# A change to a kernel

A Trainium2 kernel in raw Bass. Each change is traced through the code before it is run; then its result is given, and at the end why.

## The inputs

From the reference program:

~~~python
kernel_name = 'mk_prb_d2_jaxref_r8_09b2d6'
~~~

The reference program's inputs, by name, type and shape:

~~~text
L0_attn_x: float32 [8, 512, 128]
L0_attn_norm_w: float32 [128]
L0_attn_Wq: float32 [128, 128]
L0_attn_Wk: float32 [128, 128]
L0_attn_Wv: float32 [128, 128]
L0_attn_Wqf: float32 [8, 16]
L0_attn_Wkf: float32 [8, 16]
L0_attn_Wout: float32 [256, 128]
L0_ffn_w1_w: float32 [512, 128]
L0_ffn_w1_s: float32 [512]
L0_ffn_w2_w: float32 [512, 128]
L0_ffn_w2_s: float32 [512]
L0_ffn_h1_w: float32 [512, 512]
L0_ffn_h1_s: float32 [512]
L0_ffn_h2_w: float32 [512, 512]
L0_ffn_h2_s: float32 [512]
L0_ffn_w3_w: float32 [128, 512]
L0_ffn_w3_s: float32 [128]
L1_attn_Wq: float32 [128, 128]
L1_attn_bq: float32 [128]
L1_attn_Wk: float32 [128, 128]
L1_attn_bk: float32 [128]
L1_attn_Wv: float32 [128, 128]
L1_attn_bv: float32 [128]
L1_attn_Wo: float32 [128, 128]
L1_attn_bo: float32 [128]
L1_attn_ln_gamma: float32 [128]
L1_attn_ln_beta: float32 [128]
L1_ffn_Wg: float32 [8, 128]
L1_ffn_W1: float32 [8, 128, 512]
L1_ffn_b1: float32 [8, 512]
L1_ffn_W2: float32 [8, 512, 128]
L1_ffn_b2: float32 [8, 128]
~~~

## The kernel

This version passes the check below. Parts that the changes do not touch are left out, as marked.

~~~python
from contextlib import ExitStack
import math
import concourse.bass as bass
from concourse import mybir
F32 = mybir.dt.float32
F32R = mybir.dt.float32r
BF16 = mybir.dt.bfloat16
I32 = mybir.dt.int32
U32 = mybir.dt.uint32
ALU = mybir.AluOpType
ACT = mybir.ActivationFunctionType
AX_X = mybir.AxisListType.X
P = 128
NB, T = 8, 512
FIRST, LAST = 0, NB - 1
NT = T // P
H, D = 16, 8
G, HG = 4, 4
ROWS = 32
FC = 4
E = 8
WIN = 64
WQ = P + WIN
LIN, CAUSAL, SLIDE = range(3)
# ... lines 25 to 35 left out
SENT, PLACED = 3 * 16, HG * 16
SETUP_LOADS, FIRST_LOADS, GATE_LOADS, HIDDEN_LOADS, LATER_LOADS, EXPERT_LOADS = 5, 4, 6, 2, 17, 2
ROUTING = 6
K2 = 2
ROW = P + 2
STRIDE = NB * T + P
TILES = NB * T // P + E - 1
AFTER = E * STRIDE
REGION = AFTER + P * E
NOWHERE = 1 << 16
XB, OB, WB = 8, 4, 4
# ... lines 47 to 50 left out
GROUP = 10
PAIRS = G * GROUP
LIN_UNITS, CMAX_UNITS, CAUSAL_UNITS = tri_units("lin"), tri_units("cmax"), tri_units("causal")
SMAX_UNITS, SLIDE_UNITS = slide_units("smax"), slide_units("slide")
HALF = PAIRS // 2
# ... lines 56 to 64 left out
    return 8 if before else 0
def turned_by(d):
    return {AHEAD + HALF + 2: 0, AHEAD + PAIRS + 2: 1}.get(d)
# ... lines 68 to 73 stand in the diff
        n = a % PAIRS
        if a < PAIRS:
# ... lines 76 to 82 stand in the diff
            a += 1
        units += ["third_layer"] if d == third_at(before) else []
        units += [(SMAX_UNITS if kind == "smax" else CMAX_UNITS)[n]]
        units += ["prefix"] if d == 5 and before else []
# ... lines 87 to 93 left out
    units = []
# ... lines 95 to 106 left out
def dense_order(this, after):
    units = ["h1_0"] if after else []
# ... lines 109 to 115 left out
    units += ["h2_1"] if after else []
    units += ["h2_2"] if after else []
    units += ["hT2", "k2", "q2", "xnT2", "v2", "logits"] if this else []
# ... lines 119 to 125 stand in the diff
        return [CAUSAL_UNITS[n]] + ([f"rows{CAUSAL}_{CAUSAL_TURN[n]}"] if n in CAUSAL_TURN else [])
    for n in range(PAIRS):
# ... lines 128 to 136 stand in the diff
TIMES = {"opening": 1, "first": 1, "steady": NB - 2, "last": 1, "tail": 1}
BANKS = 7
def units_of(before, this, after):
# ... lines 140 to 143 left out
def places_of(units):
    at, done, place = 0, [0] * BANKS, {}
# ... lines 146 to 148 left out
        place[unit] = at % BANKS, done[at % BANKS]
# ... lines 150 to 172 left out
def build(nc, dram, out):
    with ExitStack() as ctx:
        def sb(name, shape, dt=F32, where=ctx):
            return where.enter_context(nc.sbuf_tensor(name, shape, dt))
        def pb(name, shape=(P, 512)):
# ... lines 178 to 191 left out
        earlier = sb("earlier_s", [P, E * E])
# ... lines 193 to 201 left out
        mrow_c, mrow_s = [sb(f"mrow_c{n}", [H * NT // 2, P], F32R) for n in range(2)], sb("mrow_s", [H * NT, P], F32R)
# ... lines 203 to 207 left out
        lg, lgs, ex, exs, gates, rank = (sb(n, [P, NT, E]) for n in ("lg", "lgs", "ex", "exs", "gates", "rank"))
        above, equal = (hrow[:, n:n + 2, :].rearrange("p a (b e) -> p (a b) e", e=E * E) for n in (0, 2))
        m1, gsum, rsum = (sb(n, [P, NT]) for n in ("m1", "gsum", "rsum"))
        gatesT = sb("gatesT_s", [P, T])
        picks, place = sb("picks", [P, NT + 1, K2 * E], BF16), sb("place", [P, NT, K2 * E])
# ... lines 213 to 219 stand in the diff
        with ExitStack() as early:
            Q1, QM, K1 = sb("Q1", [P, G, T], F32R, early), sb("QM", [P, G, T], F32R, early), sb("K1", [P, H, T], F32R, early)
# ... lines 222 to 229 left out
        late = h1T[:, :, :].rearrange("p c t -> p (c t)")
# ... lines 231 to 241 left out
        scratch = {n: nc.dram_tensor(f"slots_of_{n}", (H, ROWS, T), F32, kind="Internal").ap() for n in ("q1", "k1", "qm1", "q2", "k2")}
        sorted_rows = nc.dram_tensor("sorted_rows", (K2 * REGION, ROW), F32, kind="Internal").ap()
        counts = {
# ... lines 245 to 250 left out
            "sent_q1": SENT, "sent_k1": SENT, "sent_qm1": SENT, "sent_q2": SENT, "sent_k2": SENT,
            "slots_q1": 16, "slots_k1": PLACED, "slots_qm1": 16, "slots_q2": 16, "slots_k2": PLACED, "placed_c": 2 * PLACED, "placed_s": PLACED,
            "masked0": H // 2, "masked1": H // 2, "masked2": H // 2, "slide_edge": H // 2, "slide_middle": H // 2,
# ... lines 254 to 260 stand in the diff
            counts[f"tile_loaded{n}"] = 0
        for n in range(OB):
# ... lines 263 to 265 left out
        S = {name: ctx.enter_context(nc.semaphore(name)) for name in counts}
        def due(name, sequence, count):
            (b, ahead), each = sequence, counts[name]
            return b * each + (ahead * each + count)
        def in_bank(run, unit):
            part, b = run
# ... lines 272 to 277 left out
        def full_sem(run, unit):
            return S[f"full{PLACE[run[0]][unit][0]}"]
        def taken_sem(run, unit):
            return S[f"taken{PLACE[run[0]][unit][0]}"]
        def full_at(run, unit):
            return in_bank(run, unit) + 1
        def taken_at(run, unit):
            return in_bank(run, unit) + 1
        def bank_of(run, unit):
            return bank[PLACE[run[0]][unit][0]]
# ... lines 288 to 302 left out
        def _(sp):
# ... lines 304 to 325 left out
            for dst, src in later_loads:
                sp.dma_start(dst, src).then_inc(S["later_weights"], 16)
            sp.wait_ge(S["cleared"], 1)
            sp.dma_start(b2[0:E, :], dram["b2"]).then_inc(S["later_weights"], 16)
            assert len(later_loads) + 1 == LATER_LOADS
            def set_keys(name, cleared, parts, sem):
                sp.wait_ge(S[cleared], parts)
                for i in range(HG):
                    row = ROWS * i + 3 * D
                    sp.dma_start(slots_to[name][row:row + D, i:H:HG, :].bitcast(F32), scratch[name].rearrange("(g i) r t -> i r g t", i=HG)[i][3 * D:4 * D])\
                        .then_inc(S[sem], 16)
            def send(name, part, slots):
# ... lines 338 to 351 stand in the diff
                send(name, halves[0], (0, 2) if name in ("k1", "k2") else (0, 1))
                sp.wait_ge(taken_sem(run, name), taken_at(run, name))
                send(name, halves[1], (1,) if name in ("k1", "k2") else (2,))
            def fetch_sent(sequence, name):
                sp.wait_ge(S[f"sent_{name}"], due(f"sent_{name}", sequence, SENT))
                fetch(name)
            def place_max(run, unit, mrow, to, sem):
                sp.wait_ge(taken_sem(run, unit), taken_at(run, unit))
                n = mrow.shape[0] // HG
                for i in range(HG):
                    row = ROWS * i + 3 * D
                    sp.dma_start(to[row:row + 1, :, :].rearrange("p g (n t) -> p (g n) t", t=P).bitcast(F32),
                                 mrow[n * i:n * (i + 1), :].bitcast(F32)).then_inc(S[sem], 16)
# ... lines 365 to 367 left out
            def store(run, result_of):
                sp.wait_ge(taken_sem(run, "mixed_causal"), taken_at(run, "mixed_causal"))
                sp.dma_start(out_v[result_of], y[:, :, :]).then_inc(S["stored"], 16)
# ... lines 371 to 375 left out
            def body(run, before, this, after):
                part, b = run
# ... lines 378 to 388 left out
                if after:
                    if this:
                        sp.wait_ge(taken_sem(run, SLIDE_UNITS[-1]), taken_at(run, SLIDE_UNITS[-1]))
                    fetch_sent((b, 1), "k1")
                    fetch_sent((b, 1), "qm1")
                    fetch_sent((b, 1), "q1")
                if this:
# ... lines 396 to 406 stand in the diff
                sp.dma_start(W2[:, :, :, :].rearrange("p e c n -> p (e c) n"), dram["W2"].rearrange("e (c p) n -> p (e c) n", p=P))\
                    .then_inc(S["expert_weights"], 16)
            def load_tiles():
                sp.wait_ge(S["lists_ready"], 1)
                sp.wait_ge(S["rows_sent"], due("rows_sent", (LAST, 0), NT * K2 * 16))
# ... lines 412 to 417 stand in the diff
                    sp.dma_start(tile_rows[:, i % XB, :], sorted_rows[bass.ds(row, P), :]).then_inc(S[f"tile_loaded{i % XB}"], 16)
            set_keys("k1", "keys1_cleared", 2, "slots_set")
# ... lines 420 to 430 left out
            sp.wait_ge(S["stored"], 16 * NB)
            for n in range(OB):
                sp.wait_ge(S[f"tile_added{n}"], 16 * len(range(n, K2 * TILES, OB)))
        @block.tensor
        def _(pe):
# ... lines 436 to 467 left out
            def slide_max(run, n):
                h, parts = n // 2, []
                for j in (2 * (n % 2), 2 * (n % 2) + 1):
                    first = 0 if j == 0 else P * j - WIN
                    parts.append((WQ * (j % 2), q_part(Q1, h, P * j, P), K1[:, h, first:P * (j + 1)]))
                scores_into(run, SMAX_UNITS[n], parts)
            def causal_max(run, n):
                def part(h, j, at):
# ... lines 476 to 483 left out
            def tri_scores(run, units, keys, buf, n):
                def part(h, j, at):
# ... lines 486 to 526 left out
            def turn_causal_max(run, half):
                turn_max(run, f"causal_max{half}", mx_c[:, half, :], CMAX_UNITS[HALF * (half + 1) - 1])
# ... lines 529 to 555 left out
            def prefix(run, now):
# ... lines 557 to 564 left out
                mm.then_inc(full_sem(run, "prefix"), 1)
# ... lines 566 to 568 left out
            def pairs_stage(run, before):
                _, b = run
# ... lines 571 to 577 left out
                def beside_causal(n):
# ... lines 579 to 586 left out
                    if n == 21:
                        turn_attn(run, LIN)
                    if before and n in CAUSAL_WEIGH:
# ... lines 590 to 596 stand in the diff
                a = 0
                for d, (kind, n) in enumerate(maxima(before)):
                    while a < scores_by(before, d):
                        linear(a) if a < PAIRS else beside_causal(a - PAIRS)
# ... lines 601 to 607 left out
                    if (kind, n) == ("cmax", 0):
                        pe.wait_ge(S["slots_k2"], due("slots_k2", previous, PLACED))
                        pe.wait_ge(S["slots_q2"], due("slots_q2", previous, 16))
# ... lines 611 to 620 left out
            def slide_stage(run, before, this, after):
                _, b = run
# ... lines 623 to 662 left out
            def dense_stage(run, this, after):
                _, b = run
# ... lines 665 to 712 left out
                    project_rows(run, "logits", xnT, wgT[:, :], E)
                if after:
                    dense(run, "h2_3", h2T, hidden_b, 3)
# ... lines 716 to 723 stand in the diff
                    if n in CAUSAL_WEIGH:
                        weigh(previous, CAUSAL, CAUSAL_WEIGH[n], (SLIDE, previous))
                    if n in CAUSAL_TURN:
                        turn_heads(run, previous, CAUSAL, CAUSAL_TURN[n])
                for n in range(PAIRS):
# ... lines 729 to 742 stand in the diff
                turn_heads(run, previous, CAUSAL, 3)
                turn_attn(run, CAUSAL)
                mix_causal(run)
            def tile_turn(i):
                pe.wait_ge(S[f"tile_loaded{i % XB}"], 16 * (i // XB + 1))
                pe.transpose(tile_xT_bank(i), tile_rows[:, i % XB, 0:P], ident[:, :]).then_inc(S["tile_turned"], 1)
# ... lines 749 to 777 left out
            pe.wait_ge(S["setup_dve"], 1)
            pe.matmul(bank[BANKS - 2][:, P:2 * P], wqT, bdm, start=True, stop=True).then_inc(S["setup_pe"], 1)
# ... lines 780 to 791 stand in the diff
                pairs_stage(("steady", b), True)
                slide_stage(("steady", b), *PARTS["steady"])
                dense_stage(("steady", b), True, True)
            pairs_stage(("last", LAST), True)
# ... lines 796 to 798 left out
            for unit in UNITS["tail"][-BANKS:]:
                wait_taken(("tail", NB), unit)
            expert_tiles()
        @block.scalar
        def _(act):
            def evacuate(run, unit, to, func, scale=1.0, bias=0.0):
                act.wait_ge(full_sem(run, unit), full_at(run, unit))
# ... lines 806 to 820 left out
            def tri_unit(run, units, slot, n, func, scale, bias):
                half, u = n % 5 // 2, n % 5
# ... lines 823 to 832 left out
            def linear_stage(run, before):
                now = (run[1], 0)
                for n in range(PAIRS):
# ... lines 836 to 838 left out
                    slot = pair_slot(now, LIN, p) if n % 5 == 0 else slot_of(LIN, p)
# ... lines 840 to 845 left out
            def causal_stage(run, before):
                _, b = run
                now, previous = (b, 0), (b, -1)
                for n in range(PAIRS):
                    if before:
                        slot = pair_slot(previous, CAUSAL, n // 5, (LIN, now)) if n % 5 == 0 else slot_of(CAUSAL, n // 5)
# ... lines 852 to 856 left out
            def tail_stage(run):
                previous = (LAST, 0)
                for n in range(PAIRS):
                    slot = pair_slot(previous, CAUSAL, n // 5, (SLIDE, previous)) if n % 5 == 0 else slot_of(CAUSAL, n // 5)
                    tri_unit(run, CAUSAL_UNITS, slot, n, ACT.Exp, SCALE, 0.0)
            def slide_stage(run, before, this, after):
                _, b = run
                now, nxt, previous = (b, 0), (b, 1), (b, -1)
                other = (CAUSAL, previous) if before else (LIN, now)
                for n in range(len(SLIDE_UNITS)):
                    if this:
                        p, at = n // 4, NT * WQ * (n % 4 // 2) + 2 * WQ * (n % 2)
                        slot = pair_slot(now, SLIDE, p, other) if n % 4 == 0 else slot_of(SLIDE, p)
# ... lines 870 to 883 left out
            def dense_stage(run, this, after):
                part, b = run
# ... lines 886 to 910 left out
                    act.wait_ge(taken_sem(run, "q2"), taken_at(run, "q2"))
# ... lines 912 to 956 left out
        def _(pool):
# ... lines 958 to 968 left out
            def mask_slide(run, p):
                last_unit = SLIDE_UNITS[4 * p + 3]
                pool.wait_ge(taken_sem(run, last_unit), taken_at(run, last_unit))
                tiles = slot_of(SLIDE, p)[:, 0:2 * NT * WQ].rearrange("p (n c) -> p n c", c=WQ)
# ... lines 973 to 981 left out
            def add_input(sequence):
                pool.wait_ge(S["xn1"], due("xn1", sequence, 1))
                pool.tensor_tensor(xa[:, :, :], x_in[:, :, :], xn[:, :, :], ALU.add).then_inc(S["xa_ready"], 1)
            def fill_rows(now):
# ... lines 986 to 988 left out
                pool.tensor_copy(rows[:, :, :, 0:P], xn[:, :, :].unsqueeze(2).to_broadcast([P, NT, K2, P])).then_inc(S["rows_filled"], 1)
                pool.tensor_copy(rows[:, :, :, P + 1].bitcast(I32), token[:, :].unsqueeze(2).to_broadcast([P, NT, K2])).then_inc(S["rows_filled"], 1)
                pool.wait_ge(S["rows_filled"], due("rows_filled", now, 2))
                pool.tensor_scalar(token[:, :], token[:, :], float(T), None, ALU.add).then_inc(S["token_laps"], 1)
                pool.wait_ge(S["token_laps"], due("token_laps", now, 1))
            def send_row(now, n):
                if n == 0:
                    pool.wait_ge(S["gates_filled"], due("gates_filled", now, 1))
# ... lines 997 to 1005 stand in the diff
                if i == TILES:
                    for n in range(OB):
                        pool.wait_ge(S[f"tile_added{n}"], 16 * len(range(n, TILES, OB)))
                pool.wait_ge(S["tile_weighed"], i + 1)
                pool.indirect_dma_start(out=out.rearrange("b t d -> (b t) d"),
                                        out_offset=bass.IndirectOffsetOnAxis(ap=tile_rows[:, i % XB, P + 1:P + 2].bitcast(U32), axis=0),
                                        in_=tile_out[:, i % OB, :], in_offset=None, bounds_check=NB * T - 1, oob_is_err=False,
                                        compute_op=ALU.add).then_inc(S[f"tile_added{i % OB}"], 16)
            def body(run, before, this, after):
                _, b = run
# ... lines 1016 to 1036 left out
                pool.tensor_tensor(ex[:, :, :], euler[:, :, :], lgs[:, :, :], ALU.pow).then_inc(S["exped"], 1)
                fill_rows(now)
            def set_routing():
                pool.iota(counted[:, 0:NT], [[P, NT]], base=0, channel_multiplier=1).then_inc(S["routing_set"], 1)
# ... lines 1041 to 1047 stand in the diff
                pool.wait_ge(S["routing_set"], 3)
                pool.tensor_copy(base0[:, :], counted[:, 0:K2 * E])
                pool.tensor_copy(base[:, :], counted[:, 0:K2 * E]).then_inc(S["routing_set"], 1)
                pool.wait_ge(S["routing_set"], 4)
# ... lines 1052 to 1055 left out
                pool.memset(ones[:, :], 1.0).then_inc(S["routing_set"], 1)
                pool.wait_ge(S["routing_set"], 5)
                pool.affine_select(out=before_p[:, :], in_=ones[:, :], compare_op=ALU.is_gt, fill=0.0, base=0,
                                   pattern=[[1, P]], channel_multiplier=-1).then_inc(S["routing_set"], 1)
# ... lines 1060 to 1074 left out
            pool.memset(gatesT[:, :], 0.0).then_inc(S["cleared"], 1)
# ... lines 1076 to 1078 left out
            pool.tensor_tensor(w3T[:, :, :], w3T[:, :, :], s3.unsqueeze(1).to_broadcast([P, FC, P]), ALU.mult).then_inc(S["w3_scaled"], 1)
            send_after()
            pool.wait_ge(S["masks_ready"], 1)
            body(("first", FIRST), *PARTS["first"])
            for b in range(1, LAST):
                body(("steady", b), *PARTS["steady"])
# ... lines 1085 to 1095 stand in the diff
        def _(dve):
            def lap(name, sequence, n, ins):
                ins.then_inc(S[name], 1)
                dve.wait_ge(S[name], due(name, sequence, n))
# ... lines 1100 to 1121 left out
            def split_lo(run, sequence, name, bias=None):
                high, low = parts_of[name]
                dve.wait_ge(S[f"hi_{name}"], due(f"hi_{name}", sequence, 1))
                if bias is None:
                    ins = dve.tensor_tensor(low, bank_of(run, name)[:, :], high.bitcast(F32), ALU.subtract)
                else:
                    ins = dve.scalar_tensor_tensor(out=low, in0=bank_of(run, name)[:, :], scalar=bias, in1=high.bitcast(F32),
# ... lines 1129 to 1139 left out
            def slide_max(run, n):
                h = n // 2
                def part(j, at):
# ... lines 1143 to 1145 left out
            def causal_max(run, n):
                def part(h, j, at):
# ... lines 1148 to 1159 left out
            def negate_max(run, unit, mrow):
                dve.wait_ge(full_sem(run, unit), full_at(run, unit))
                dve.tensor_scalar(mrow[:, :], bank_of(run, unit)[0:mrow.shape[0], 0:P], -1.0, None, ALU.mult).then_inc(taken_sem(run, unit), 1)
# ... lines 1163 to 1182 left out
            def by_expert(x):
                return x.rearrange("p t (k e) -> p t k e", e=E)
            def shift_logits(run, now):
                dve.wait_ge(taken_sem(run, "logits"), taken_at(run, "logits"))
                lap("choice_laps", now, 1, dve.tensor_reduce(m1[:, :], lg[:, :, :], AX_X, ALU.max))
                dve.tensor_tensor(lgs[:, :, :], lg[:, :, :], m1[:, :].unsqueeze(2).to_broadcast([P, NT, E]), ALU.subtract).then_inc(S["shifted"], 1)
            def choose_experts(now):
# ... lines 1190 to 1192 left out
                lap("choice_laps", now, 2, dve.tensor_tensor(equal4, other, own, ALU.is_equal))
                lap("choice_laps", now, 3, dve.tensor_tensor(equal[:, :, :], equal[:, :, :], earlier[:, :].unsqueeze(1).to_broadcast([P, NT, E * E]), ALU.mult))
                lap("choice_laps", now, 4, dve.tensor_tensor(above[:, :, :], above[:, :, :], equal[:, :, :], ALU.add))
                lap("choice_laps", now, 5, dve.tensor_reduce(rank[:, :, :], above4, AX_X, ALU.add))
                for k in range(K2):
# ... lines 1198 to 1229 stand in the diff
                KE, KT, J = K2 * E, K2 * TILES, TILES - E + 2
                at = 0
                views = []
                for size in (KE, J, KT, KE * J, KE, K2 * E * E, KE, KE, KE, KT * E, KT, KT):
                    views.append(work[:, at:at + size])
                    at += size
                assert at <= WB * T
# ... lines 1237 to 1266 stand in the diff
                if i >= WB:
                    dve.wait_ge(S["tile_out_full"], i - WB + 1)
                e = dve.value_load(list_e[0:1, i:i + 1], min_val=0, max_val=E - 1)
                dve.tensor_copy(w_in[:, i % WB, :].unsqueeze(1), W1[:, bass.ds(e, 1), :])
                dve.tensor_copy(tile_b1[:, i % WB, :].unsqueeze(1), b1[:, :].rearrange("p (e c) -> p e c", c=FC)[:, bass.ds(e, 1), :])
                dve.tensor_copy(w_out[:, i % WB, :].unsqueeze(1), W2[:, :, :, :].rearrange("p e c n -> p e (c n)")[:, bass.ds(e, 1), :])\
                    .then_inc(S["tile_staged"], 1)
# ... lines 1274 to 1276 left out
            def add_mixed(run, sequence):
                dve.wait_ge(S["y_init"], due("y_init", sequence, 1))
                dve.wait_ge(full_sem(run, "mixed_causal"), full_at(run, "mixed_causal"))
                dve.tensor_tensor(y[:, :, :], bank_of(run, "mixed_causal")[:, :].rearrange("p (t n) -> p t n", n=P), y[:, :, :], ALU.add)\
                    .then_inc(taken_sem(run, "mixed_causal"), 1)
            def gate(run, c):
                dve.wait_ge(taken_sem(run, f"gate{c}"), taken_at(run, f"gate{c}"))
                dve.wait_ge(full_sem(run, f"up{c}"), full_at(run, f"up{c}"))
                dve.scalar_tensor_tensor(out=hidden_a[c], in0=bank_of(run, f"up{c}")[:, :], scalar=s2[:, c:c + 1],
                                         in1=hidden_a[c], op0=ALU.mult, op1=ALU.mult).then_inc(taken_sem(run, f"up{c}"), 1)
            def take_gates(run):
                take(run, "gatesT", gatesT[0:E, :], lambda x: x[0:E, :])
# ... lines 1289 to 1296 stand in the diff
                        divide_rows(run, now, LIN, LIN_TURN[a])
                    if a == PAIRS + 5:
                        divide_rows(run, now, LIN, 2)
                    if a == PAIRS + 15:
                        divide_rows(run, now, LIN, 3)
                    if a == PAIRS + 21:
# ... lines 1303 to 1309 stand in the diff
                a = 0
                for d, (kind, n) in enumerate(maxima(before)):
                    while a < scores_by(before, d):
                        beside_scores(a)
                        a += 1
                    if d == third_at(before):
                        dve.wait_ge(S["xa_ready"], due("xa_ready", now, 1))
                        dve.wait_ge(full_sem(run, "third_layer"), full_at(run, "third_layer"))
# ... lines 1318 to 1323 stand in the diff
                    if (kind, n) == ("cmax", 7):
                        take_gates(run)
                    if before and turned_by(d) is not None:
                        negate_max(run, f"causal_max{turned_by(d)}", mrow_c[turned_by(d)])
                while a < 2 * PAIRS:
                    beside_scores(a)
                    a += 1
            def slide_stage(run, before, this, after):
                _, b = run
# ... lines 1333 to 1364 left out
            def dense_stage(run, this, after):
                _, b = run
# ... lines 1367 to 1372 left out
                if this:
# ... lines 1374 to 1376 left out
                    dve.tensor_tensor(x1[:, :, :], bank_of(run, "mixed_first")[:, :].rearrange("p (t n) -> p t n", n=P), xs[:, :, :], ALU.add)\
                        .then_inc(taken_sem(run, "mixed_first"), 1)
                    dve.wait_ge(taken_sem(run, "mixed_first"), taken_at(run, "mixed_first"))
                    dve.sem_inc(S["x1_ready"], 1)
# ... lines 1381 to 1385 left out
                    dve.wait_ge(full_sem(run, "v2"), full_at(run, "v2"))
                    dve.tensor_tensor(V2[:, :, :, 0:D], bank_of(run, "v2")[:, :].rearrange("p (t h d) -> p t h d", t=NT, d=D),
                                      bv1[:, :].rearrange("p (h d) -> p h d", d=D).unsqueeze(1).to_broadcast([P, NT, H, D]), ALU.add)\
                        .then_inc(taken_sem(run, "v2"), 1)
                    take(run, "logits", lg[:, :, :], lambda x: x[:, 0:NT * E].rearrange("p (t e) -> p t e", e=E))
                    shift_logits(run, now)
# ... lines 1392 to 1398 stand in the diff
                def beside_scores(n):
                    if n in (18, 28, 38):
# ... lines 1401 to 1421 stand in the diff
                add_mixed(run, previous)
            first_stats((0, 0))
# ... lines 1424 to 1428 left out
            dve.tensor_tensor(bdm, bank[BANKS - 2][:, 0:P], blocks, ALU.mult).then_inc(S["setup_dve"], 1)
# ... lines 1430 to 1432 left out
            dve.memset(K1[:, 0:H // 2, :].bitcast(F32), 0.0).then_inc(S["keys1_cleared"], 1)
            slide_stage(("opening", -1), False, False, True)
            dense_stage(("opening", -1), False, True)
            dve.wait_ge(S["gate_weights"], 16 * GATE_LOADS)
            dve.wait_ge(S["cleared"], 1)
            dve.tensor_copy(causal_neg[:, T - P:T], causal_f)
            dve.tensor_scalar(slide_top[:, :], slide_f[:, WIN:P], -1.0, HUGE, ALU.is_ge, ALU.mult)
            dve.tensor_copy(slide_neg[:, :], slide_f).then_inc(S["masks_ready"], 1)
            dve.wait_ge(S["later_weights"], 16 * LATER_LOADS)
            pairs_stage(("first", FIRST), False, True)
            slide_stage(("first", FIRST), *PARTS["first"])
            dense_stage(("first", FIRST), True, True)
            for b in range(1, LAST):
                pairs_stage(("steady", b), True, True)
                slide_stage(("steady", b), *PARTS["steady"])
                dense_stage(("steady", b), True, True)
            pairs_stage(("last", LAST), True, False)
            slide_stage(("last", LAST), *PARTS["last"])
# ... lines 1451 to 1457 stand in the diff
                take_xT(i)
def lay_out(i):
# ... lines 1460 to 1497 left out
~~~

## The check

Each version is built for the chip and then run in the instruction-level simulator with its race detector on. The run must end, and the outputs must be finite and agree with the reference within bounds. A version can fail by a data race, a semaphore race, a deadlock, NaN or inf, wrong values, a read of memory that it has not written, or a refusal by the build. The simulator fills memory that was never written with NaN and refuses most reads of bytes that still belong to an earlier tile.

## Change 1, to the kernel above

~~~diff
--- before.py
+++ after.py
@@ -68,6 +68,8 @@
 LIN_WEIGH, LIN_TURN = {16: 0, 26: 1, 36: 2}, {23: 0, 33: 1}
 CAUSAL_WEIGH, CAUSAL_TURN = {16: 0, 26: 1, 36: 2}, {23: 0, 33: 1}
 SLIDE_WEIGH, SLIDE_TURN = {12: 0, 20: 1, 30: 2}, {17: 0, 25: 1}
+def turned_at(before):
+    return 31 if before else 0
 def pairs_order(before):
     units, a = [], 0
     def score(a):
@@ -76,7 +78,7 @@
             return [LIN_UNITS[n]] + ([f"rows{LIN}_{LIN_TURN[n]}"] if n in LIN_TURN else [])
         return ([CAUSAL_UNITS[n]] if before else []) + ([f"rows{LIN}_2"] if n == 5 else []) + ([f"rows{LIN}_3"] if n == 15 else []) +\
             ([f"cols{LIN}"] if n == 21 else []) + ([f"rows{CAUSAL}_{CAUSAL_TURN[n]}"] if before and n in CAUSAL_TURN else []) +\
-            (["slide_max"] if n == 31 else [])
+            (["slide_max"] if n == turned_at(before) else [])
     for d, (kind, n) in enumerate(maxima(before)):
         while a < scores_by(before, d):
             units += score(a)
@@ -119,7 +121,8 @@
     units += ["h2_3"] if after else []
     return units
 def tail_scores_by(n):
-    return max(0, n - HALF - 9)
+    return max(0, n - HALF - 7)
+LISTED = {12: 0, 20: 1, 30: 2}
 def tail_order():
     units, a = ["prefix"], 0
     def score(n):
@@ -128,9 +131,10 @@
         while a < tail_scores_by(n):
             units += score(a)
             a += 1
-        units += [CMAX_UNITS[n]] + (["gatesT"] if n == 7 else []) + (["causal_max0"] if n == HALF + 2 else [])
+        units += [CMAX_UNITS[n]] + (["gatesT"] if n == 15 else []) + (["causal_max0"] if n == HALF else [])
+    units += ["causal_max1"]
     for a in range(a, PAIRS):
-        units += (["causal_max1"] if a == 12 else []) + score(a)
+        units += score(a)
     return units + [f"rows{CAUSAL}_2", f"rows{CAUSAL}_3", f"cols{CAUSAL}", "mixed_causal"]
 PARTS = {"opening": (False, False, True), "first": (False, True, True), "steady": (True, True, True), "last": (True, True, False),
          "tail": (True, False, False)}
@@ -213,7 +217,7 @@
         base, base0 = sb("base", [P, K2 * E]), sb("base0", [P, K2 * E])
         slot, slot_i = sb("slot", [P, NT * K2]), sb("slot_i", [P, NT * K2], U32)
         rows, pad_row = sb("rows", [P, NT, K2, ROW]), sb("pad_row", [P, ROW])
-        pad_i, lane = sb("pad_i", [P, K2 * E], U32), sb("lane", [P, 1])
+        pad_at = sb("pad_at", [P, K2 * E], I32)
         token, counted = sb("token", [P, NT]), sb("counted", [P, K2 * TILES], I32)
         before_p, ones = sb("before_p", [P, P], BF16), sb("ones", [P, P], BF16)
         list_e, list_r = sb("list_e", [P, K2 * TILES], I32), sb("list_r", [P, K2 * TILES], I32)
@@ -254,7 +258,7 @@
             "heads_out0": G, "heads_out1": G, "heads_out2": G, "heads_copied0": G, "heads_copied1": G, "heads_copied2": G,
             "x1_ready": 1, "shifted": 1, "exped": 1, "gated": 1, "picked": 1, "placed": 1, "rows_filled": 2, "gates_filled": 1,
             "token_laps": 1, "hidden_ready": 1, "third_added": 1, "rows_sent": NT * K2 * 16,
-            "routing_set": 0, "after_sent": 0, "pads_sent": 0, "pads_counted": 0, "list_laps": 0, "lists_ready": 0,
+            "late_k2": 0, "late_q2": 0, "routing_set": 0, "after_sent": 0, "pads_sent": 0, "pads_counted": 0, "list_laps": 0, "lists_ready": 0,
             "tile_staged": 0, "tile_turned": 0, "tile_xT_ready": 0, "tile_hidden_full": 0, "tile_gelu": 0, "tile_out_full": 0, "tile_weighed": 0,
         }
         for n in range(XB):
@@ -338,14 +342,15 @@
                 view = scratch[name].rearrange("h (s d) t -> s h d t", d=D)
                 for s in slots:
                     sp.dma_start(view[s], part.bitcast(F32)).then_inc(S[f"sent_{name}"], 16)
-            def fetch(name):
+            def fetch(name, groups=slice(0, G), sem="slots"):
                 to = slots_to[name]
                 if name in ("k1", "k2"):
-                    groups = scratch[name].rearrange("(g i) r t -> i r g t", i=HG)
+                    by_row = scratch[name].rearrange("(g i) r t -> i r g t", i=HG)
                     for i in range(HG):
-                        sp.dma_start(to[ROWS * i:ROWS * i + 3 * D, i:H:HG, :].bitcast(F32), groups[i][0:3 * D]).then_inc(S[f"slots_{name}"], 16)
+                        sp.dma_start(to[ROWS * i:ROWS * i + 3 * D, HG * groups.start + i:HG * groups.stop:HG, :].bitcast(F32), by_row[i][0:3 * D, groups])\
+                            .then_inc(S[f"{sem}_{name}"], 16)
                 else:
-                    sp.dma_start(to[:, :, :].bitcast(F32), scratch[name].rearrange("(g i) r t -> (i r) g t", i=HG)).then_inc(S[f"slots_{name}"], 16)
+                    sp.dma_start(to[:, groups, :].bitcast(F32), scratch[name].rearrange("(g i) r t -> (i r) g t", i=HG)[:, groups]).then_inc(S[f"{sem}_{name}"], 16)
             def split_and_send(run, sequence, name):
                 halves = parts_of[name]
                 sp.wait_ge(S[f"hi_{name}"], due(f"hi_{name}", sequence, 1))
@@ -396,11 +401,22 @@
                     split_and_send(run, (b, 0), "k2")
                     if before:
                         sp.wait_ge(S["heads_out1"], due("heads_out1", (b, -1), G))
-                    fetch_sent((b, 0), "k2")
-                    fetch_sent((b, 0), "q2")
+                    if after:
+                        fetch_sent((b, 0), "k2")
+                        fetch_sent((b, 0), "q2")
+                    else:
+                        for name in ("k2", "q2"):
+                            sp.wait_ge(S[f"sent_{name}"], due(f"sent_{name}", (b, 0), SENT))
+                        for half, sem in ((slice(0, G // 2), "slots"), (slice(G // 2, G), "late")):
+                            fetch("k2", half, sem)
+                            fetch("q2", half, sem)
             def tail():
+                sp.wait_ge(S["pads_counted"], 1)
+                sp.wait_ge(S["routing_set"], ROUTING)
+                for n in range(K2 * E):
+                    row = sp.value_load(pad_at[0:1, n:n + 1], min_val=0, max_val=K2 * REGION - P)
+                    sp.dma_start(sorted_rows[bass.ds(row, P), :], pad_row[:, :]).then_inc(S["pads_sent"], 16)
                 place_causal(("tail", NB))
-                store(("tail", NB), LAST)
             def load_experts():
                 sp.wait_ge(S["heads_out2"], due("heads_out2", (LAST, 0), G))
                 sp.dma_start(W1[:, :, :], dram["W1"].rearrange("e p n -> p e n")).then_inc(S["expert_weights"], 16)
@@ -412,6 +428,8 @@
                 sp.wait_ge(S["pads_sent"], 16 * K2 * E)
                 sp.wait_ge(S["after_sent"], 16 * K2 * E)
                 for i in range(K2 * TILES):
+                    if i == XB:
+                        store(("tail", NB), LAST)
                     if i >= XB:
                         sp.wait_ge(S[f"tile_added{(i - XB) % OB}"], 16 * ((i - XB) // OB + 1))
                     row = sp.value_load(list_r[0:1, i:i + 1], min_val=0, max_val=K2 * REGION - P)
@@ -590,7 +608,7 @@
                         weigh(previous, CAUSAL, CAUSAL_WEIGH[n], (LIN, now))
                     if before and n in CAUSAL_TURN:
                         turn_heads(run, previous, CAUSAL, CAUSAL_TURN[n])
-                    if n == 31:
+                    if n == turned_at(before):
                         turn_max(run, "slide_max", mx_s[:, :], SMAX_UNITS[-1])
                 pe.wait_ge(S["slots_k1"], due("slots_k1", now, PLACED))
                 pe.wait_ge(S["slots_qm1"], due("slots_qm1", now, 16))
@@ -716,8 +734,6 @@
             def tail_stage(run):
                 previous = (LAST, 0)
                 prefix(run, previous)
-                pe.wait_ge(S["slots_k2"], due("slots_k2", previous, PLACED))
-                pe.wait_ge(S["slots_q2"], due("slots_q2", previous, 16))
                 a = 0
                 def scores(n):
                     causal(run, previous, n)
@@ -729,14 +745,19 @@
                     while a < tail_scores_by(n):
                         scores(a)
                         a += 1
+                    if n == 0:
+                        pe.wait_ge(S["slots_k2"], due("slots_k2", previous, PLACED))
+                        pe.wait_ge(S["slots_q2"], due("slots_q2", previous, 16))
+                    if n == HALF:
+                        pe.wait_ge(S["late_k2"], PLACED)
+                        pe.wait_ge(S["late_q2"], 16)
                     causal_max(run, n)
-                    if n == 7:
+                    if n == 15:
                         turn_gates(run, previous)
-                    if n == HALF + 2:
+                    if n == HALF:
                         turn_causal_max(run, 0)
+                turn_causal_max(run, 1)
                 for a in range(a, PAIRS):
-                    if a == 12:
-                        turn_causal_max(run, 1)
                     scores(a)
                 turn_heads(run, previous, CAUSAL, 2)
                 weigh(previous, CAUSAL, 3)
@@ -780,12 +801,11 @@
             pe.wait_ge(S["first_weights"], 16 * FIRST_LOADS)
             slide_stage(("opening", -1), False, False, True)
             dense_stage(("opening", -1), False, True)
-            pe.wait_ge(S["masks_ready"], 1)
+            pe.wait_ge(S["slots_set"], 16 * (3 + HG))
+            pairs_stage(("first", FIRST), False)
             pe.wait_ge(S["routing_set"], ROUTING)
-            pe.wait_ge(S["slots_set"], 16 * (3 + HG))
             pe.wait_ge(S["slots2_set"], 16 * (2 + HG))
             pe.wait_ge(S["later_weights"], 16 * LATER_LOADS)
-            pairs_stage(("first", FIRST), False)
             slide_stage(("first", FIRST), *PARTS["first"])
             dense_stage(("first", FIRST), True, True)
             for b in range(1, LAST):
@@ -997,9 +1017,6 @@
                     pool.wait_ge(S["placed"], due("placed", now, 1))
                 pool.indirect_dma_start(out=sorted_rows, out_offset=bass.IndirectOffsetOnAxis(ap=slot_i[:, n:n + 1], axis=0),
                                         in_=rows[:, n // K2, n % K2, :], in_offset=None).then_inc(S["rows_sent"], 16)
-            def send_pad(n):
-                pool.indirect_dma_start(out=sorted_rows, out_offset=bass.IndirectOffsetOnAxis(ap=pad_i[:, n:n + 1], axis=0),
-                                        in_=pad_row[:, :], in_offset=None).then_inc(S["pads_sent"], 16)
             def add_tile(i):
                 if i == 0:
                     pool.wait_ge(S["stored"], 16 * NB)
@@ -1041,7 +1058,6 @@
                 pool.wait_ge(S["routing_set"], 1)
                 pool.tensor_copy(token[:, :], counted[:, 0:NT]).then_inc(S["routing_set"], 1)
                 pool.wait_ge(S["routing_set"], 2)
-                pool.tensor_copy(lane[:, :], token[:, 0:1])
                 for k in range(K2):
                     last = pool.iota(counted[:, E * k:E * (k + 1)], [[STRIDE, E]], base=REGION * k, channel_multiplier=0)
                 last.then_inc(S["routing_set"], 1)
@@ -1085,11 +1101,8 @@
             body(("last", LAST), *PARTS["last"])
             for n in range(NT * K2):
                 send_row((LAST, 0), n)
-            pool.wait_ge(S["pads_counted"], 1)
             for p in range(H // 2):
                 mask_tri(("tail", NB), (LAST, 0), CAUSAL, CAUSAL_UNITS, p)
-                for n in range(K2):
-                    send_pad(K2 * p + n)
             for i in range(K2 * TILES):
                 add_tile(i)
         @block.vector
@@ -1198,32 +1211,31 @@
                     last = dve.tensor_scalar(picks[:, 0:NT, E * k:E * (k + 1)], rank[:, :, :], float(k), None, ALU.is_equal)
                 last.then_inc(S["picked"], 1)
                 dve.wait_ge(S["picked"], due("picked", now, 1))
+            def place_rows(run, now):
+                wide = by_expert(place[:, :, :])
+                dve.wait_ge(full_sem(run, "prefix"), full_at(run, "prefix"))
+                prefix = bank_of(run, "prefix")[:, 0:(NT + 1) * K2 * E].rearrange("p (t n) -> p t n", t=NT + 1)
+                lap("choice_laps", now, 6, dve.tensor_tensor(place[:, :, :], prefix[:, 0:NT, :], base[:, :].unsqueeze(1).to_broadcast([P, NT, K2 * E]), ALU.add))
+                dve.tensor_tensor(base[:, :], prefix[:, NT, :], base[:, :], ALU.add).then_inc(taken_sem(run, "prefix"), 1)
+                lap("choice_laps", now, 7, dve.tensor_tensor(place[:, :, :], place[:, :, :], picks[:, 0:NT, :], ALU.mult))
+                dve.wait_ge(S["rows_filled"], due("rows_filled", now, 2))
+                lap("choice_laps", now, 8, dve.tensor_reduce(slot[:, :].rearrange("p (t k) -> p t k", k=K2), wide, AX_X, ALU.add))
+                lap("choice_laps", now, 9, dve.tensor_copy(slot_i[:, :], slot[:, :]))
+                dve.sem_inc(S["placed"], 1)
             def weigh_experts(now):
                 wide, flat = by_expert(place[:, :, :]), by_expert(picks[:, 0:NT, :])
                 dve.wait_ge(S["exped"], due("exped", now, 1))
-                lap("choice_laps", now, 6, dve.scalar_tensor_tensor(out=exs[:, :, :], in0=rank[:, :, :], scalar=1.5, in1=ex[:, :, :], op0=ALU.is_lt, op1=ALU.mult))
-                lap("choice_laps", now, 7, dve.tensor_reduce(gsum[:, :], exs[:, :, :], AX_X, ALU.add))
-                lap("choice_laps", now, 8, dve.reciprocal(rsum[:, :], gsum[:, :]))
+                lap("choice_laps", now, 10, dve.scalar_tensor_tensor(out=exs[:, :, :], in0=rank[:, :, :], scalar=1.5, in1=ex[:, :, :], op0=ALU.is_lt, op1=ALU.mult))
+                lap("choice_laps", now, 11, dve.tensor_reduce(gsum[:, :], exs[:, :, :], AX_X, ALU.add))
+                lap("choice_laps", now, 12, dve.reciprocal(rsum[:, :], gsum[:, :]))
                 dve.tensor_tensor(gates[:, :, :], exs[:, :, :], rsum[:, :].unsqueeze(2).to_broadcast([P, NT, E]), ALU.mult).then_inc(S["gated"], 1)
                 dve.wait_ge(S["gated"], due("gated", now, 1))
-                lap("choice_laps", now, 9, dve.tensor_tensor(wide, flat, gates[:, :, :].unsqueeze(2).to_broadcast([P, NT, K2, E]), ALU.mult))
-                dve.wait_ge(S["rows_filled"], due("rows_filled", now, 2))
+                lap("choice_laps", now, 13, dve.tensor_tensor(wide, flat, gates[:, :, :].unsqueeze(2).to_broadcast([P, NT, K2, E]), ALU.mult))
                 dve.tensor_reduce(rows[:, :, :, P], wide, AX_X, ALU.add).then_inc(S["gates_filled"], 1)
-            def place_rows(run, now):
-                wide = by_expert(place[:, :, :])
-                dve.wait_ge(S["gates_filled"], due("gates_filled", now, 1))
-                dve.wait_ge(full_sem(run, "prefix"), full_at(run, "prefix"))
-                prefix = bank_of(run, "prefix")[:, 0:(NT + 1) * K2 * E].rearrange("p (t n) -> p t n", t=NT + 1)
-                lap("choice_laps", now, 10, dve.tensor_tensor(place[:, :, :], prefix[:, 0:NT, :], base[:, :].unsqueeze(1).to_broadcast([P, NT, K2 * E]), ALU.add))
-                dve.tensor_tensor(base[:, :], prefix[:, NT, :], base[:, :], ALU.add).then_inc(taken_sem(run, "prefix"), 1)
-                lap("choice_laps", now, 11, dve.tensor_tensor(place[:, :, :], place[:, :, :], picks[:, 0:NT, :], ALU.mult))
-                lap("choice_laps", now, 12, dve.tensor_reduce(slot[:, :].rearrange("p (t k) -> p t k", k=K2), wide, AX_X, ALU.add))
-                lap("choice_laps", now, 13, dve.tensor_copy(slot_i[:, :], slot[:, :]))
-                dve.sem_inc(S["placed"], 1)
             def count_pads(run):
                 dve.wait_ge(taken_sem(run, "prefix"), taken_at(run, "prefix"))
-                dve.tensor_scalar(pad_i[:, :], base[:, :], lane[:, 0:1], None, ALU.add).then_inc(S["pads_counted"], 1)
-            def list_tiles():
+                dve.tensor_copy(pad_at[:, :], base[:, :]).then_inc(S["pads_counted"], 1)
+            def list_tiles(part):
                 def lap_list(n, ins):
                     ins.then_inc(S["list_laps"], 1)
                     dve.wait_ge(S["list_laps"], n)
@@ -1237,30 +1249,33 @@
                 n_rows, steps, tile_no, more, tiles, befores, starts, ends, jumps, done, expert, row = views
                 def by_k(x):
                     return x.rearrange("p (k e) -> p k e", k=K2)
-                dve.tensor_copy(tile_no, counted[:, :])
-                lap_list(1, dve.tensor_tensor(n_rows, base[:, :], base0[:, :], ALU.subtract))
-                lap_list(2, dve.tensor_scalar(steps, tile_no[:, 0:J], float(P), None, ALU.mult))
-                lap_list(3, dve.tensor_tensor(more.rearrange("p (n j) -> p n j", j=J), n_rows.unsqueeze(2).to_broadcast([P, KE, J]),
-                                              steps.unsqueeze(1).to_broadcast([P, KE, J]), ALU.is_gt))
-                lap_list(4, dve.tensor_reduce(tiles, more.rearrange("p (n j) -> p n j", j=J), AX_X, ALU.add))
                 four = befores.rearrange("p (k e j) -> p k e j", k=K2, j=E)
-                lap_list(5, dve.tensor_tensor(four, by_k(tiles).unsqueeze(2).to_broadcast([P, K2, E, E]),
-                                              earlier[:, :].rearrange("p (e j) -> p e j", j=E).unsqueeze(1).to_broadcast([P, K2, E, E]), ALU.mult))
-                lap_list(6, dve.tensor_reduce(by_k(starts), four, AX_X, ALU.add))
-                dve.tensor_tensor(ends, starts, tiles, ALU.add)
-                lap_list(7, dve.tensor_scalar(jumps, tiles, -float(P), float(STRIDE), ALU.mult, ALU.add))
                 past = done.rearrange("p (k i e) -> p k i e", k=K2, e=E)
-                lap_list(8, dve.tensor_tensor(past, tile_no[:, 0:TILES].unsqueeze(1).unsqueeze(3).to_broadcast([P, K2, TILES, E]),
-                                              by_k(ends).unsqueeze(2).to_broadcast([P, K2, TILES, E]), ALU.is_ge))
-                lap_list(9, dve.tensor_reduce(by_k(expert), past, AX_X, ALU.add))
-                lap_list(10, dve.tensor_scalar(expert, expert, float(E - 1), None, ALU.min))
-                dve.tensor_copy(list_e[:, :], expert)
-                lap_list(11, dve.tensor_tensor(past, past, by_k(jumps).unsqueeze(2).to_broadcast([P, K2, TILES, E]), ALU.mult))
-                lap_list(12, dve.tensor_reduce(by_k(row), past, AX_X, ALU.add))
-                lap_list(13, dve.scalar_tensor_tensor(out=row, in0=tile_no, scalar=float(P), in1=row, op0=ALU.mult, op1=ALU.add))
-                lap_list(14, dve.tensor_scalar(row[:, TILES:KT], row[:, TILES:KT], float(REGION - P * TILES), None, ALU.add))
-                lap_list(15, dve.tensor_copy(list_r[:, :], row))
-                dve.sem_inc(S["lists_ready"], 1)
+                if part == 0:
+                    dve.tensor_copy(tile_no, counted[:, :])
+                    lap_list(1, dve.tensor_tensor(n_rows, base[:, :], base0[:, :], ALU.subtract))
+                    lap_list(2, dve.tensor_scalar(steps, tile_no[:, 0:J], float(P), None, ALU.mult))
+                    lap_list(3, dve.tensor_tensor(more.rearrange("p (n j) -> p n j", j=J), n_rows.unsqueeze(2).to_broadcast([P, KE, J]),
+                                                  steps.unsqueeze(1).to_broadcast([P, KE, J]), ALU.is_gt))
+                    lap_list(4, dve.tensor_reduce(tiles, more.rearrange("p (n j) -> p n j", j=J), AX_X, ALU.add))
+                if part == 1:
+                    lap_list(5, dve.tensor_tensor(four, by_k(tiles).unsqueeze(2).to_broadcast([P, K2, E, E]),
+                                                  earlier[:, :].rearrange("p (e j) -> p e j", j=E).unsqueeze(1).to_broadcast([P, K2, E, E]), ALU.mult))
+                    lap_list(6, dve.tensor_reduce(by_k(starts), four, AX_X, ALU.add))
+                    dve.tensor_tensor(ends, starts, tiles, ALU.add)
+                    lap_list(7, dve.tensor_scalar(jumps, tiles, -float(P), float(STRIDE), ALU.mult, ALU.add))
+                    lap_list(8, dve.tensor_tensor(past, tile_no[:, 0:TILES].unsqueeze(1).unsqueeze(3).to_broadcast([P, K2, TILES, E]),
+                                                  by_k(ends).unsqueeze(2).to_broadcast([P, K2, TILES, E]), ALU.is_ge))
+                    lap_list(9, dve.tensor_reduce(by_k(expert), past, AX_X, ALU.add))
+                if part == 2:
+                    lap_list(10, dve.tensor_scalar(expert, expert, float(E - 1), None, ALU.min))
+                    dve.tensor_copy(list_e[:, :], expert)
+                    lap_list(11, dve.tensor_tensor(past, past, by_k(jumps).unsqueeze(2).to_broadcast([P, K2, TILES, E]), ALU.mult))
+                    lap_list(12, dve.tensor_reduce(by_k(row), past, AX_X, ALU.add))
+                    lap_list(13, dve.scalar_tensor_tensor(out=row, in0=tile_no, scalar=float(P), in1=row, op0=ALU.mult, op1=ALU.add))
+                    lap_list(14, dve.tensor_scalar(row[:, TILES:KT], row[:, TILES:KT], float(REGION - P * TILES), None, ALU.add))
+                    lap_list(15, dve.tensor_copy(list_r[:, :], row))
+                    dve.sem_inc(S["lists_ready"], 1)
             def stage_tile(i):
                 if i == 0:
                     dve.wait_ge(S["expert_weights"], 16 * EXPERT_LOADS)
@@ -1289,8 +1304,6 @@
             def pairs_stage(run, before, after):
                 _, b = run
                 now, previous = (b, 0), (b, -1)
-                if before:
-                    weigh_experts(previous)
                 def beside_scores(a):
                     n = a % PAIRS
                     if a in LIN_TURN:
@@ -1303,7 +1316,7 @@
                         take(run, f"cols{LIN}", attnT[:, LIN, :])
                     if a >= PAIRS and n in CAUSAL_TURN and before:
                         divide_rows(run, previous, CAUSAL, CAUSAL_TURN[n])
-                    if a == PAIRS + 31:
+                    if a == PAIRS + turned_at(before):
                         negate_max(run, "slide_max", mrow_s)
                         if after:
                             first_stats((b, 1))
@@ -1318,6 +1331,8 @@
                         dve.sem_inc(S["third_added"], 1)
                         dve.tensor_tensor(xs[:, :, :], bank_of(run, "third_layer")[:, :].rearrange("p (t n) -> p t n", n=P), xa[:, :, :], ALU.add)\
                             .then_inc(taken_sem(run, "third_layer"), 1)
+                        if before:
+                            weigh_experts(previous)
                     slide_max(run, n) if kind == "smax" else causal_max(run, n)
                     if d == 5 and before:
                         place_rows(run, previous)
@@ -1392,7 +1407,6 @@
                     choose_experts(now)
             def tail_stage(run):
                 previous = (LAST, 0)
-                weigh_experts(previous)
                 place_rows(run, previous)
                 count_pads(run)
                 a = 0
@@ -1401,21 +1415,25 @@
                         copy_heads(previous, CAUSAL, n // 10 - 1)
                     if n in CAUSAL_TURN:
                         divide_rows(run, previous, CAUSAL, CAUSAL_TURN[n])
+                    if n in LISTED:
+                        list_tiles(LISTED[n])
                 for n in range(PAIRS):
                     while a < tail_scores_by(n):
                         beside_scores(a)
                         a += 1
                     causal_max(run, n)
-                    if n == 7:
+                    if n == 9:
+                        weigh_experts(previous)
+                    if n == 15:
                         take_gates(run)
-                    if n == HALF + 2:
+                    if n == HALF:
                         negate_max(run, "causal_max0", mrow_c[0])
+                negate_max(run, "causal_max1", mrow_c[1])
                 for a in range(a, PAIRS):
-                    if a == 12:
-                        negate_max(run, "causal_max1", mrow_c[1])
-                        list_tiles()
                     beside_scores(a)
                 divide_rows(run, previous, CAUSAL, 2)
+                for i in range(2):
+                    stage_tile(i)
                 copy_heads(previous, CAUSAL, 3)
                 divide_rows(run, previous, CAUSAL, 3)
                 take(run, f"cols{CAUSAL}", attnT[:, CAUSAL, :])
@@ -1451,7 +1469,6 @@
             dense_stage(("last", LAST), True, False)
             tail_stage(("tail", NB))
             for i in range(2):
-                stage_tile(i)
                 take_xT(i)
             for i in range(2, K2 * TILES):
                 stage_tile(i)
~~~

### Trace

1. Hunks in order.
- `turned_at` moves the `slide_max` unit to second-half n = 0 when there is no block before.
- `tail_scores_by` becomes n - 27. `gatesT` goes to n = 15, `causal_max0` to n = 20, `causal_max1` after n = 39. `LISTED` is new.
- `pad_at` [128,16] I32 replaces `pad_i` and `lane`. `late_k2` and `late_q2` semaphores are new.
- `fetch` takes a group slice. The last block fetches k2/q2 in two halves.
- Sync writes the pads with plain DMAs. `store` of the last block moves into `load_tiles` at i == 8.
- Tensor: tail waits are split; the `masks_ready` wait is removed; `routing_set`, `slots2_set` and `later_weights` waits go behind the first `pairs_stage`.
- Pool loses `send_pad`, the `pads_counted` wait and `lane`.
- Vector: `place_rows` precedes `weigh_experts`, laps are renumbered, `list_tiles` has three parts, and `stage_tile` 0 and 1 run earlier.

2. `turned_at(False)` = 0, so the unit falls at a = 40. The Tensor side calls `turn_max(run, "slide_max", ..., SMAX_UNITS[-1])` in `beside_causal(0)`; Vector negates at `a == PAIRS + turned_at(before)`. Could a reach 40 before the last slide maximum? `scores_by` is left out, but all three sites (units, Tensor, Vector) take the same loop, so their order agrees. Every linear score matmul precedes the transpose, so a row placed in the query slots after `taken` cannot overtake a linear read: matmuls complete in program order per the Trainium skill's TensorE page.

3. Tail loop by hand. n = 0 to 27: no scores. n = 28: `scores(0)`. n = 39: bound 12, so 0..11 are done; then `causal_max1`, then 12..39. The units list, Tensor and Vector all give CMAX 15 then gatesT, CMAX 20 then `causal_max0`, CMAX 39 then `causal_max1`. `causal_max0` needs CMAX_UNITS[19], taken before. Half 1 rows are needed from pair 20, and the `causal_max1` turn precedes pair 12. Rotation over 7 banks has one agreed order, so no cycle arises there.

4. Split fetch. For `slice(2,4)` and i = 1: target heads `9:16:4` = 9, 13; source `by_row[1][0:24, 2:4]`; shapes [24,2,512] match. q2: `to[:, 2:4, :]` with [128,2,512]. Semaphores: k2 has four DMAs of 16 = 64 = PLACED in `slots` and 64 in `late_k2`; q2 gives 16 and 16. Thus `due("slots_k2", (7,0), PLACED)` = 512 is met by the first half. Does any unit under 20 touch heads 8..15? Forty units over 16 heads put five units per two heads, so unit 19 ends at head 7 and unit 20 starts at head 8. The wait at `n == HALF` covers this.

5. The placed maximum row also lies inside the q2 fetch region. `place_max` waits `taken` of `causal_max0`, which follows Tensor work behind the `slots_q2` wait; for half 1 behind `late_q2`. The overwrites are ordered.

6. Pads. `count_pads` waits `taken` of prefix, then copies `base` to `pad_at`; sync waits `pads_counted` and `routing_set` 6 before `value_load`. `pad_row` is initialised in left-out lines. Addresses: base of an expert is its next free row, and STRIDE = 4096 + 128 leaves 128 rows, so pads miss both real rows and the next expert. The maximum stays under K2*REGION - 128. All 16 transfers of 16 give 256, matching `16 * K2 * E`. They now run beside Pool's indirect row writes, on distinct rows; concurrency is safe by address.

7. Routing laps: does 6..9 run before 10..13? In the tail, `place_rows` comes first and weigh is at n = 9. In steady runs place is at d == 5, weigh at `third_at`. The line `return 8 if before else 0` fits `third_at`, whose def line is not printed; 8 is after 5. `place` is reused by weigh lap 13, after lap 8 read it and was waited for. `rows_filled` is awaited in `place_rows` before `slot_i` is written, and Vector order carries it to the write of `rows[:, :, :, P]`.

8. Can weigh at d = 8 block? It follows `dve.wait_ge(S["xa_ready"], ...)`; Pool's `send_row` waits `gates_filled`. A cycle would need Pool to send the row before `add_input` of that block; that order is in left-out lines, so it stays unproven.

9. Removed `masks_ready` on Tensor. Vector writes `slide_neg` and reads masks in `slide_max` on the same engine; the skill's VectorE page denies that drain alone makes such a read safe. Formerly Tensor's wait carried the order through `full`. Now? With `third_at(False)` = 0, Vector waits `xa_ready` before the first `slide_max`, and Pool executes `pool.wait_ge(S["masks_ready"], 1)` before `body(("first", FIRST)...)`. If `add_input` sits in that body, the chain masks, Pool, `xa_ready`, Vector is restored. The prefix is absent from the first pairs, so the later `routing_set` wait suits its use; `slots2_set` concerns second-layer keys.

10. Store at i == 8. Pool `add_tile(0)` waits `stored` 128; sync stores before waiting on `tile_added0`, so no cycle. Vector's early `stage_tile(0)` waits `expert_weights`; `load_experts` must already precede `load_tiles`, since sync at i = 8 needs tiles weighed with these weights. `lists_ready` comes at a = 30, before. What `tile_rows`, `w_in` and `w_out` share with live attention buffers is left out. The `assert at <= WB * T` suggests the list scratch shares a tile buffer, and lap 15 is waited before staging.

11. `list_tiles` parts run at a = 12, 20, 30, all after the loop over n, since 12 scores precede it. Laps 1..15 keep order, and views are recomputed identically each call.

12. Weighing: no printed line yields a certain failure. The riskiest new access is Vector's mask read in the first `slide_max`, closed by the `xa_ready` wait behind Pool's `masks_ready` wait; next are early tile loads and staging over possibly shared storage, and Pool's order in step 8. The forecast is a pass with those hidden-line risks left.

Verdict before the run: it passes the check (chance of passing: 73 in 100).

### Result

The version failed with a data race.

~~~text
RaceCondition: Single-core race (core 0)
READ(slide_neg_s) without proper synchronization with prior op WRITE(slide_neg_s) which is DVE instruction #36, but this READ is only synchronized with DVE instructions through #33.
Prior Instruction I-15742 : DVE TensorCopy out=[dt.bfloat16@slide_neg_s_set:[[192, 128], [1, 192]]] in=[dt.float32@x1_set+128:[[512, 128], [1, 192]]]  update:S[masks_ready]++1
Current Instruction I-15749 : DVE TENSOR_TENSOR_REDUCE_ADD_MAX wait:S[full2]>=5 out=[dt.bfloat16@xnT_s_set:[[1024, 128], [1, 128]], dt.float32@mx_s_set:[[128, 128], [1, 1]]] in=[dt.float32@bank2_set:[[512, 128], [1, 128]], dt.bfloat16@slide_neg_s_set+64:[[192, 128], [1, 128]], -1000000000000000000000000000000, 1] isa_opcode=174 verify=True op_name=TENSOR_TENSOR_REDUCE_ADD_MAX rd1_en=True subdim=0 shape=CustomDveShape.TTSS imm2=0.0 row=1 perf_max=0 stateful=False 
~~~

## Trying a fix

The message reports Vector against Vector: current instruction I-15749, the masked maximum into mx_s with wait full2>=5, reads slide_neg_s, whose writer I-15742 is DVE instruction #36. The read is ordered only behind DVE instructions through #33. The three writes causal_neg, slide_top and slide_neg precede it without a wait, and only the last increments masks_ready. Before the change Tensor waited for masks_ready ahead of the first pairs_stage, so full carried that order to Vector. The removed pe.wait_ge(S["masks_ready"], 1) set the fault off. Step 9 names this read but relies on xa_ready, which evidently does not carry the order here; the reason likely lies in left-out lines. A repair has to put the completion of all three writes before Vector's mask reads. Vector's own wait before its first pairs_stage does so and leaves Tensor free of it.

~~~diff
--- before.py
+++ after.py
@@ -1458,4 +1458,5 @@
             dve.tensor_copy(slide_neg[:, :], slide_f).then_inc(S["masks_ready"], 1)
             dve.wait_ge(S["later_weights"], 16 * LATER_LOADS)
+            dve.wait_ge(S["masks_ready"], 1)
             pairs_stage(("first", FIRST), False, True)
             slide_stage(("first", FIRST), *PARTS["first"])
~~~

The increment sits on the last of three mask writes, so Vector's wait orders slide_neg and the two masks written before it ahead of every pairs_stage read. It counts to one, which that earlier instruction supplies, so it cannot deadlock, and no buffer grows. What remains is a second fault hidden so far: Tensor's weight wait now behind the first pairs_stage, the split fetch, pads from sync, or early staging over shared storage. These leave moderate confidence. Chance of passing: 66 in 100.

The patched version passed the check.

The pass confirms that waiting for the mask write closes the race and that no other fault in the change stops the check; the patched version was not run on a chip. The patch cures the fault. It keeps the whole change, and Vector gives up only running on past unfinished mask writes. The same line directly after the `slide_neg` copy would do. Why `xa_ready` carries no order remains a guess at left-out lines.

## Why change 1 failed

The rule is the checker's: program order on Vector is not synchronization. Before the change Tensor's wait protected the read through `full`. The Trainium skill's VectorE page agrees that DRAIN does not make a same-engine read after write safe. Harm on a chip is unclear: that page also measured one intervening Vector operation removing the stale read, and whether one stands here is not certain.

The trace in hindsight. Step 9 went wrong. It found the removed wait, knew that it had carried the order through `full`, and knew that engine order is not enough. It then restored the order with a chain that it had not established: "If `add_input` sits in that body, the chain masks, Pool, `xa_ready`, Vector is restored." Step 12 dropped the "if" and called the access closed "by the `xa_ready` wait behind Pool's `masks_ready` wait".

The printed `add_input` waits only for `xn1` before it increments `xa_ready`; nothing in it depends on `masks_ready`, and the place where it is called for block 0 is not printed. The value `third_at(False) = 0` was likewise read off a `return` whose function name is not printed.

The counts hold: 512 for `slots_k2`, 256 for `pads_sent`, and `tail_scores_by(39)` = 12. The patched version passes with them unchanged.

To carry over. When a change removes one engine's wait on a semaphore, list every access that relied on it through a later semaphore, including accesses on the engine that made the write. Accept a replacement chain only if each of its links is shown to come after that write.
